# A change to a kernel

A Trainium2 kernel in raw Bass. Each change is traced through the code before it is run; then its result is given, and at the end why.

## The inputs

From the reference program:

~~~python
kernel_name = 'mk_conv_seq_d1_conv_nchw256_r2_f9725c'
_drawn_inputs = setup_inputs
def setup_inputs(seed: int=0):
    np.random.seed(seed)
    _w = jnp.asarray
    def _rec_inputs():
        import jax
        import jax.numpy as jnp
        _gk = jax.random.key(seed)
        x = -0.0002928 + 1 * jax.random.normal(jax.random.fold_in(_gk, 1), (4, 128, 32, 32), jnp.float32)
        return x
    x = _rec_inputs()
    def _L0_conv_setup():
        import jax, jax.numpy as jnp
        import numpy as np
        DIM = 128
        GROUPS = 32
        EPS = 1e-06
        key = jax.random.key(seed)
        ks = jax.random.split(key, 7)
        B, C, H, W = (4, DIM, 32, 32)
        s = 1.0 / np.sqrt(C)
        return {'x': jax.random.normal(ks[0], (B, C, H, W), dtype=jnp.float32), 'gamma': jnp.ones((C,), dtype=jnp.float32), 'beta': jnp.zeros((C,), dtype=jnp.float32), 'w_qkv': jax.random.normal(ks[1], (3 * C, C), dtype=jnp.float32) * s, 'b_qkv': jnp.zeros((3 * C,), dtype=jnp.float32), 'w_proj': jax.random.normal(ks[2], (C, C), dtype=jnp.float32) * s, 'b_proj': jnp.zeros((C,), dtype=jnp.float32)}
    _L0_conv_all = _L0_conv_setup()
    _L0_conv_in = {k: v for k, v in _L0_conv_all.items() if k in ('gamma', 'beta', 'w_qkv', 'b_qkv', 'w_proj', 'b_proj')}
    del _L0_conv_all
    return {'x': x, 'L0_conv_gamma': _L0_conv_in['gamma'], 'L0_conv_beta': _L0_conv_in['beta'], 'L0_conv_w_qkv': _L0_conv_in['w_qkv'], 'L0_conv_b_qkv': _L0_conv_in['b_qkv'], 'L0_conv_w_proj': _L0_conv_in['w_proj'], 'L0_conv_b_proj': _L0_conv_in['b_proj']}
def setup_inputs(seed=0):
    import zlib
    import numpy as np
    out = dict(_drawn_inputs(seed))
    spreads = {'L0_conv_gamma': (1.0, 0.2),
     'L0_conv_beta': (0.0, 0.1),
     'L0_conv_b_qkv': (0.0, 0.1),
     'L0_conv_b_proj': (0.0, 0.1)}
    factors = {}
    for name, (base, spread) in spreads.items():
        noise = np.random.default_rng([zlib.crc32(name.encode()), seed]).standard_normal(out[name].shape)
        drawn = base * np.exp(spread * noise) if base else spread * noise
        out[name] = jnp.asarray(drawn.astype(out[name].dtype))
    for name, factor in factors.items():
        out[name] = (out[name] * factor).astype(out[name].dtype)
    return out
~~~

## The kernel

This version passes the check below. Parts that the changes do not touch are left out, as marked.

~~~python
from contextlib import ExitStack
import math
import concourse.bass as bass
from concourse import mybir
ALU = mybir.AluOpType
ACT = mybir.ActivationFunctionType
F32 = mybir.dt.float32
BF16 = mybir.dt.bfloat16
F16 = mybir.dt.float16
U32 = mybir.dt.uint32
AX_X = mybir.AxisListType.X
P = 128
B = 4
N = 1024
GROUP = 4
EPS = 1e-6
# ... lines 17 to 22 stand in the diff
PT_RING = 6
LAG = 4
LAST = G - 1
LATE = G - 4
Z_BOUND = math.sqrt(GROUP * N)
T_MAX = 2.0
C_PER_A = P * Z_BOUND
V_MAX = 4.0
# ... lines 31 to 37 stand in the diff
LOG2_P = 10
# ... lines 39 to 45 stand in the diff
        def pb(name, shape, dt=F32):
            return ctx.enter_context(nc.psum_tensor(name, shape, dt))
        def sem(name):
            return ctx.enter_context(nc.semaphore(name))
# ... lines 50 to 67 stand in the diff
        a_diag = sb("a_diag", [P, P], BF16)
        w_diag = sb("w_diag", [P, P], BF16)
        warm = sb("warm", [P, HALF], F16)
        zero32 = sb("zero32", [P, P])
        group_avg = sb("group_avg", [P, P])
        group_sum = sb("group_sum", [P, P // GROUP])
        minus_half = sb("minus_half", [P, 1])
        wpT = sb("wpT", [P, P])
        a_raw = sb("a_raw", [P, P])
        w_raw = sb("w_raw", [P, P])
        c_raw = sb("c_raw", [P, 1])
# ... lines 79 to 81 left out
        ct = sb("ct", [P, 1])
        bo = sb("bo", [P, 1])
        a_rowmax = sb("a_rowmax", [P, 1])
        a_max = sb("a_max", [P, 4])
        w_max = sb("w_max", [P, 4])
        a_inv = sb("a_inv", [P, 1])
        w_inv = sb("w_inv", [P, 1])
        a_hi = sb("a_hi", [P, P], F16)
        a_lo = sb("a_lo", [P, P], F16)
        w_hi = sb("w_hi", [P, P], F16)
        w_lo = sb("w_lo", [P, P], F16)
# ... lines 93 to 98 stand in the diff
        var_in = sb("var_in", [P, B])
        neg_mean = sb("neg_mean", [P, B])
        var_eps = sb("var_eps", [P, B])
        rstd = sb("rstd", [P, B])
        rg = sb("rg", [P, B])
        z32 = sb("z32", [P, N])
        z_hi = sb("z_hi", [P, B * N], F16)
        z_lo = sb("z_lo", [P, B * N], F16)
        t_hi = sb("t_hi", [P, B * N], F16)
        t_lo = sb("t_lo", [P, B * N], F16)
        v_hi = sb("v_hi", [P, B * N], F16)
        v_lo = sb("v_lo", [P, B * N], F16)
        row_max = sb("row_max", [P, G])
        exp_bias = sb("exp_bias", [P, G])
        row_sum = sb("row_sum", [P, G])
        rinv = sb("rinv", [P, G])
        probs = sb("probs", [P, RING, N])
        p_hl = sb("p_hl", [P, RING, 2, N], F16)
        ptT = sb("ptT", [P, PT_RING, 2, TILES, P], F16)
        ident16 = sb("ident16", [P, P], F16)
        oT_sb = sb("oT_sb", [P, 2, P])
        w_ident = sb("w_ident", [P, P])
        late_rinv = sb("late_rinv", [P, G - LATE, P])
        out_sb = sb("out_sb", [P, B * N])
# ... lines 123 to 135 stand in the diff
        ginv_ready = sem("ginv_ready")
        gs_ready = sem("gs_ready")
# ... lines 138 to 149 stand in the diff
        wpT_psum = sem("wpT_psum")
        w_psum = sem("w_psum")
        bo_psum = sem("bo_psum")
        araw_ready = sem("araw_ready")
        esc_ready = sem("esc_ready")
        bo_ready = sem("bo_ready")
        ct_ready = sem("ct_ready")
        amax_row = sem("amax_row")
        adiag_ready = sem("adiag_ready")
        wdiag_ready = sem("wdiag_ready")
        amax_psum = sem("amax_psum")
        wmax_psum = sem("wmax_psum")
        craw_ready = sem("craw_ready")
# ... lines 163 to 168 left out
        ainv_ready = sem("ainv_ready")
# ... lines 170 to 172 left out
        wraw_ready = sem("wraw_ready")
        wmax_ready = sem("wmax_ready")
# ... lines 175 to 179 left out
        bn_done = sem("bn_done")
        chan_ready = sem("chan_ready")
        mean_psum = sem("mean_psum")
        dev_ready = sem("dev_ready")
        var_ready = sem("var_ready")
        var_psum = sem("var_psum")
        mean_ready = sem("mean_ready")
        vareps_ready = sem("vareps_ready")
        rstd_ready = sem("rstd_ready")
# ... lines 189 to 194 stand in the diff
        thi_ready = sem("thi_ready")
        tlo_ready = sem("tlo_ready")
        v_psum = sem("v_psum")
        vhi_ready = sem("vhi_ready")
        vlo_ready = sem("vlo_ready")
        scores_ready = sem("scores_ready")
        max_ready = sem("max_ready")
        bias_ready = sem("bias_ready")
# ... lines 203 to 218 left out
        spread_ready = sem("spread_ready")
        out_ready = sem("out_ready")
        stored = sem("stored")
        def stat(b, which):
            return o_ps[:, b, 3 * P + which:3 * P + which + 1] if b < 2 else misc[:, which, 0:1]
        def turned_half(g, which):
            if g == LAST - 2:
                return misc[:, which].bitcast(F16)
# ... lines 227 to 257 stand in the diff
                    sp.wait_ge(phi_ready, g + 1)
                    sp.dma_start(ptT[:, g % PT_RING, 0], p_hl[:, g % RING, 0], transpose=True
                                 ).then_inc(hi_transposed[g % RING], 16)
                if g < LAST - 2:
# ... lines 262 to 274 stand in the diff
            nc.gpsimd.memset(zero32[:], 0.0).then_inc(zeroed, 1)
            pool.wait_ge(zeroed, 1)
            nc.gpsimd.affine_select(out=ident32[:], in_=zero32[:], compare_op=ALU.not_equal, fill=1.0, base=0,
                                    pattern=[[-1, P]], channel_multiplier=1).then_inc(consts, 1)
            def power(b):
                pool.wait_ge(vareps_ready, b + 1)
                nc.gpsimd.tensor_tensor(rstd[:, b:b + 1], var_eps[:, b:b + 1], minus_half[:], ALU.pow
                                        ).then_inc(rstd_ready, 1)
                pool.wait_ge(rstd_ready, b + 1)
                pool.wait_ge(gs_ready, 1)
                nc.gpsimd.tensor_tensor(rg[:, b:b + 1], rstd[:, b:b + 1], gs[:], ALU.mult).then_inc(rg_ready, 1)
            def shift(b):
                pool.wait_ge(rg_ready, b + 1)
                pool.wait_ge(mean_ready, b + 1)
                nc.gpsimd.tensor_tensor(nmr[:, b:b + 1], neg_mean[:, b:b + 1], rg[:, b:b + 1], ALU.mult
# ... lines 290 to 296 stand in the diff
                                        ).then_inc(z_ready, 1)
            def z_high(b, half):
                cols = slice(half * HALF, (half + 1) * HALF)
                pool.wait_ge(z_ready, z_part(b, half))
                nc.gpsimd.tensor_copy(z_hi[:, b * N + half * HALF:b * N + (half + 1) * HALF], z32[:, cols]
# ... lines 302 to 308 stand in the diff
            def p_low(g):
                pool.wait_ge(phi_ready, g + 1)
                wait(pool, lo_transposed[g % RING], 16 * (g // RING))
# ... lines 312 to 329 stand in the diff
            pool.wait_ge(wraw_ready, 1)
            nc.gpsimd.tensor_tensor(w_out[:], w_max[:, 2:3], g_max[:, 1:2], ALU.mult).then_inc(wout_ready, 1)
            nc.gpsimd.tensor_scalar(w_n[:], w_raw[:], w_inv[:], None, ALU.mult).then_inc(wn_ready, 1)
            pool.wait_ge(wn_ready, 1)
            nc.gpsimd.tensor_copy(w_hi[:], w_n[:]).then_inc(whi_ready, 1)
            pool.wait_ge(whi_ready, 1)
            nc.gpsimd.tensor_tensor(w_lo[:], w_n[:], w_hi[:], ALU.subtract).then_inc(w_ready, 1)
            for g in range(G):
                b, s = divmod(g, TILES)
                p_low(g)
                if g == LATE - CT:
                    pool.wait_ge(wout_ready, 1)
                    nc.gpsimd.tensor_scalar(w_ident[:], ident32[:], w_out[:], None, ALU.mult).then_inc(wident_ready, 1)
# ... lines 343 to 345 left out
                if g in (3, 4):
                    normalise(1, g - 3)
                    z_low(1, g - 3)
                if s == 7 and b + 2 < B:
                    power(b + 2)
                    normalise(b + 2, 0)
                if b >= 1 and b + 1 < B:
                    if s == 0:
                        normalise(b + 1, 1)
                    if s in (1, 3):
                        z_high(b + 1, s // 2)
                    if s in (2, 4):
# ... lines 358 to 366 stand in the diff
                nc.scalar.activation(z_hi[:, cols], x_sb[:, cols], ACT.Identity, bias=nmr[:, b:b + 1],
                                     scale=rg[:, b:b + 1]).then_inc(zhi_ready, 1)
            def t_high(b, half):
                act.wait_ge(t_psum, t_part(b, half))
                first = P if b == 0 and half == 0 else 0
                nc.scalar.activation(t_hi[:, b * N + half * HALF + first:b * N + (half + 1) * HALF],
                                     misc[:, half, first:HALF], ACT.Identity, bias=ct[:]).then_inc(thi_ready, 1)
            def v_high(b, half):
                act.wait_ge(v_psum, b * 2 + half + 1)
                nc.scalar.activation(v_hi[:, b * N + half * HALF:b * N + (half + 1) * HALF], misc[:, half],
                                     ACT.Copy).then_inc(vhi_ready, 1)
            def exponentials(g):
                if g == 0:
                    act.wait_ge(esc_ready, 2)
                act.wait_ge(bias_ready, g + 1)
                wait(act, plo_ready, g - RING + 1)
                nc.scalar.activation(probs[:, g % RING], scores[:, g % SLOTS], ACT.Exp, bias=exp_bias[:, g:g + 1],
                                     scale=esc[:], accum_out=row_sum[:, g:g + 1]).then_inc(exp_ready, 1)
            def p_high(g):
# ... lines 386 to 404 stand in the diff
            t_high(0, 0)
            act.wait_ge(amax_safe, 1)
            act.wait_ge(escs_ready, 2)
            nc.scalar.activation(neg_esc[:], a_max[:, 2:3], ACT.Copy, scale=esc_s[:, 1:2]).then_inc(esc_ready, 1)
            nc.scalar.activation(esc[:], a_max[:, 2:3], ACT.Copy, scale=esc_s[:, 0:1]).then_inc(esc_ready, 1)
            t_high(0, 1)
            for g in range(G):
# ... lines 412 to 417 stand in the diff
                if s in (0, 1) and b >= 1:
                    v_high(b, s)
                if g in (3, 4):
                    z_high(1, g - 3)
                if s in (6, 7) and b + 1 < B:
                    t_high(b + 1, s - 6)
            def late_sums(pair):
                act.wait_ge(spread_psum, pair * 2 + 2)
                nc.scalar.activation(late_rinv[:, pair * 2:pair * 2 + 2], misc[:, 0, pair * 2 * P:(pair * 2 + 2) * P],
                                     ACT.Copy).then_inc(spread_ready, 1)
# ... lines 428 to 431 left out
            nc.scalar.activation(ptT[:, (LAST - 1) % PT_RING, 1].rearrange("p k q -> p (k q)"),
                                 turned_half(LAST - 1, 1), ACT.Copy).then_inc(lo_moved, 1)
            act.wait_ge(hi_turned, 2)
            act.wait_ge(pv_ready, LAST - PT_RING + 1)
            act.wait_ge(hi_moved, 1)
            nc.scalar.activation(ptT[:, LAST % PT_RING, 0].rearrange("p k q -> p (k q)"), turned_half(LAST, 0), ACT.Copy
                                 ).then_inc(hi_moved, 1)
            late_sums(1)
# ... lines 440 to 459 stand in the diff
            dve.wait_ge(const_dve, 3)
            nc.vector.tensor_scalar(group_avg[:].rearrange("p (g j) -> p g j", j=GROUP),
# ... lines 462 to 469 stand in the diff
                nc.vector.tensor_scalar(dev[:, b:b + 1], chan_mv[:, b, 0:1], stat(b, 0), None, ALU.subtract
                                        ).then_inc(dev_ready, 1)
                nc.vector.tensor_scalar(neg_mean[:, b:b + 1], stat(b, 0), -1.0, None, ALU.mult
                                        ).then_inc(mean_ready, 1)
                dve.wait_ge(dev_ready, b + 1)
                nc.vector.tensor_scalar(var_in[:, b:b + 1], dev[:, b:b + 1], dev[:, b:b + 1], chan_mv[:, b, 1:2],
                                        ALU.mult, ALU.add).then_inc(var_ready, 1)
            def group_var(b):
                dve.wait_ge(var_psum, b + 1)
                nc.vector.tensor_scalar(var_eps[:, b:b + 1], stat(b, 1), EPS, None, ALU.add
                                        ).then_inc(vareps_ready, 1)
            def t_low(b, half):
                dve.wait_ge(thi_ready, t_part(b, half))
                first = P if b == 0 and half == 0 else 0
                cols = slice(b * N + half * HALF + first, b * N + (half + 1) * HALF)
                nc.vector.scalar_tensor_tensor(out=t_lo[:, cols], in0=misc[:, half, first:HALF], scalar=ct[:],
                                               in1=t_hi[:, cols], op0=ALU.add, op1=ALU.subtract
                                               ).then_inc(tlo_ready, 1)
            def v_low(b, half):
                dve.wait_ge(vhi_ready, b * 2 + half + 1)
                cols = slice(b * N + half * HALF, b * N + (half + 1) * HALF)
                nc.vector.tensor_tensor(v_lo[:, cols], misc[:, half], v_hi[:, cols], ALU.subtract
                                        ).then_inc(vlo_ready, 1)
            def maxima(g):
                dve.wait_ge(scores_ready, g + 1)
                nc.vector.tensor_reduce(row_max[:, g:g + 1], scores[:, g % SLOTS], AX_X, ALU.max
# ... lines 496 to 499 left out
                nc.vector.tensor_scalar(exp_bias[:, g:g + 1], row_max[:, g:g + 1], neg_esc[:],
                                        LOG2_P * math.log(2.0), ALU.mult, ALU.add).then_inc(bias_ready, 1)
# ... lines 502 to 504 left out
            def scale_output(g):
                dve.wait_ge(pv_ready, g + 1)
                dve.wait_ge(rinv_ready, g + 1)
                if g >= LATE:
# ... lines 509 to 511 left out
                    else:
                        dve.wait_ge(out_ready, g - 1)
                    nc.vector.tensor_tensor(oT_sb[:, g % 2], o_ps[:, g % 2, 0:P], late_rinv[:, g - LATE], ALU.mult
# ... lines 515 to 519 left out
                nc.vector.tensor_scalar(oT_sb[:, g % 2], o_ps[:, g % 2, 0:P], rinv[:, g:g + 1], w_out[:],
                                        ALU.mult, ALU.mult).then_inc(oT_ready, 1)
            def add_input(g):
                if g < LATE:
                    dve.wait_ge(turned, g + 1)
                    channels = o_ps[:, g % 2, P:2 * P]
                else:
                    dve.wait_ge(oT_ready, g + 1)
                    channels = oT_sb[:, g % 2]
# ... lines 529 to 536 stand in the diff
            group_mean(0)
            dve.wait_ge(gmax_all, 1)
            nc.vector.tensor_scalar(g_max[:, 1:2], g_max[:, 0:1], G_TINY, None, ALU.max).then_inc(gmax_safe, 1)
            dve.wait_ge(gmax_safe, 1)
            nc.vector.reciprocal(g_inv[:], g_max[:, 1:2]).then_inc(ginv_ready, 1)
            dve.wait_ge(araw_ready, 1)
            nc.vector.tensor_reduce(a_rowmax[:], a_raw[:], AX_X, ALU.max, apply_absolute_value=True
                                    ).then_inc(amax_row, 1)
# ... lines 545 to 547 left out
            nc.vector.tensor_scalar(c_raw[:], scores[:, 0, HALF:HALF + 1], g_inv[:], None, ALU.mult
                                    ).then_inc(craw_ready, 1)
            dve.wait_ge(craw_ready, 1)
            nc.vector.tensor_reduce(c_abs[:], c_raw[:], AX_X, ALU.max, apply_absolute_value=True
# ... lines 552 to 554 left out
            nc.vector.scalar_tensor_tensor(out=a_max[:, 0:1], in0=c_abs[:], scalar=1.0 / C_PER_A, in1=a_rowmax[:],
                                           op0=ALU.mult, op1=ALU.max).then_inc(amax_ready, 1)
            dve.wait_ge(amax_ready, 1)
            nc.vector.tensor_scalar(a_diag[:], ident32[:], a_max[:, 0:1], None, ALU.mult).then_inc(adiag_ready, 1)
            dve.wait_ge(rg_ready, 1)
            dve.wait_ge(mean_ready, 1)
            nc.vector.tensor_scalar(z32[:, 0:HALF], x_sb[:, 0:HALF], neg_mean[:, 0:1], rg[:, 0:1],
                                    ALU.add, ALU.mult).then_inc(z_ready, 1)
            dve.wait_ge(amax_psum, 1)
            nc.vector.tensor_reduce(a_max[:, 1:2], o_ps[:, 1, 0:P], AX_X, ALU.max).then_inc(amax_all, 1)
            dve.wait_ge(amax_all, 1)
            nc.vector.tensor_scalar(a_max[:, 2:3], a_max[:, 1:2], 1.0 / T_MAX, TINY, ALU.mult, ALU.max
                                    ).then_inc(amax_safe, 1)
            dve.wait_ge(amax_safe, 1)
# ... lines 569 to 589 stand in the diff
                done = g - LAG - 1
                if done >= 0:
                    scale_output(done)
                if done >= 1:
                    add_input(done - 1)
                if s == 1 and b >= 1:
                    t_low(b, 1)
                if s in (2, 3) and b >= 1:
                    v_low(b, s - 2)
                if s in (4, 5) and 1 <= b < B - 2:
                    channel_stats(b + 2, s - 4)
# ... lines 601 to 611 left out
                if g == 0:
                    dve.wait_ge(wmax_psum, 1)
                    nc.vector.tensor_reduce(w_max[:, 1:2], o_ps[:, 1, 2 * P:3 * P], AX_X, ALU.max).then_inc(wmax_all, 1)
                    dve.wait_ge(wmax_all, 1)
                    nc.vector.tensor_scalar(w_max[:, 2:3], w_max[:, 1:2], 1.0 / V_MAX, TINY, ALU.mult, ALU.max
                                            ).then_inc(wmax_safe, 1)
                    dve.wait_ge(wmax_safe, 1)
                    nc.vector.reciprocal(w_inv[:], w_max[:, 2:3]).then_inc(winv_ready, 1)
                    t_low(0, 1)
                if g == 1:
                    channel_stats(1, 0)
# ... lines 623 to 630 stand in the diff
                    v_low(0, 1)
                if g in (4, 5):
                    channel_stats(2, g - 4)
            def move(g, which, turned_so_far, moved_so_far, moved):
                dve.wait_ge((hi_turned, lo_turned)[which], turned_so_far)
                wait(dve, moved, moved_so_far)
                dve.wait_ge(pv_ready, g - PT_RING + 1)
# ... lines 638 to 656 left out
        def _(pe):
            def group_mean(b):
                pe.wait_ge(chan_ready, b + 1)
                nc.tensor.matmul(stat(b, 0), group_avg[:], chan_mv[:, b, 0:1], start=True, stop=True
                                 ).then_inc(mean_psum, 1)
            def group_var(b):
                pe.wait_ge(var_ready, b + 1)
# ... lines 664 to 678 stand in the diff
                    cols = slice(first, first + P)
                    dst = misc[:, half, k * P:(k + 1) * P]
                    nc.tensor.matmul(dst, z_hi[:, cols], w_hi[:], start=True, stop=False)
                    nc.tensor.matmul(dst, z_hi[:, cols], w_lo[:], start=False, stop=False)
                    last = nc.tensor.matmul(dst, z_lo[:, cols], w_hi[:], start=False, stop=True)
                last.then_inc(v_psum, 1)
            def score_tile(g):
                b, s = divmod(g, TILES)
                if s == 0:
                    pe.wait_ge(thi_ready, t_part(b, 0) if b else 1)
# ... lines 689 to 702 stand in the diff
                        pe.wait_ge(tlo_ready, t_part(b, 0) if b else 1)
                    last = nc.tensor.matmul(dst, t_lo[:, rows], z_hi[:, cols], start=False, stop=True)
                last.then_inc(scores_ready, 1)
            def values(g):
                b = g // TILES
                if g < LAST - 1:
                    pe.wait_ge(hi_transposed[g % RING], 16 * (g // RING + 1))
                else:
                    pe.wait_ge(hi_moved, g - LAST + 2)
                if g < LATE + 2:
                    wait(pe, out_ready, g - 1)
                else:
                    pe.wait_ge(oT_ready, g - 1)
                def product(weights, v, start, stop):
                    a, b = (v, weights) if g >= LATE else (weights, v)
                    return nc.tensor.matmul(dst, a, b, start=start, stop=stop)
                dst = o_ps[:, g % 2, 0:P]
                for k in range(TILES):
                    if g % TILES == 0 and k % CT == 0:
                        pe.wait_ge(vlo_ready, b * 2 + k // CT + 1)
                    keys = slice(b * N + k * P, b * N + (k + 1) * P)
# ... lines 724 to 730 left out
                for k in range(TILES):
                    keys = slice(b * N + k * P, b * N + (k + 1) * P)
                    last = product(ptT[:, g % PT_RING, 1, k], v_hi[:, keys], False, k == TILES - 1)
                last.then_inc(pv_ready, 1)
            def turn_half(g, which, made, done):
                pe.wait_ge(made, g + 1)
                for k in range(TILES):
                    last = nc.tensor.transpose(turned_half(g, which)[:, k * P:(k + 1) * P],
                                               p_hl[:, g % RING, which, k * P:(k + 1) * P], ident16[:])
                last.then_inc(done, 1)
            def turn(g):
                pe.wait_ge(oT_ready, g + 1)
                nc.tensor.transpose(o_ps[:, g % 2, P:2 * P], oT_sb[:, g % 2], ident32[:]).then_inc(turned, 1)
            def spread(g):
                pe.wait_ge(rinv_ready, g + 1)
                nc.tensor.matmul(misc[:, 0, (g - LATE) * P:(g - LATE + 1) * P], rinv[:, g:g + 1].broadcast_to([P, P]),
                                 w_ident[:], start=True, stop=True).then_inc(spread_psum, 1)
            def warm_up(count):
                for _ in range(count):
                    nc.tensor.matmul(scores[:, 1, 0:HALF], ones16[:], warm[:], start=True, stop=True)
# ... lines 751 to 784 stand in the diff
            nc.tensor.matmul(misc[:, 1, 0:P], a_lo[:], z_hi[:, 0:P], start=False, stop=True).then_inc(t_psum, 1)
            t_products(0, 0)
            for g in range(G):
                b, s = divmod(g, TILES)
                score_tile(g)
                if g == TILES - 2:
                    pe.wait_ge(vlo_ready, 1)
                    group_mean(2)
                if g == 0:
                    pe.wait_ge(wdiag_ready, 1)
                    nc.tensor.matmul(o_ps[:, 1, 2 * P:3 * P], onesb[:], w_diag[:], start=True, stop=True
                                     ).then_inc(wmax_psum, 1)
# ... lines 797 to 805 stand in the diff
                    values(g - LAG)
                if g > LAG:
                    turn(g - LAG - 1)
                if g == 2:
                    pe.wait_ge(w_ready, 1)
                    for half in range(2):
                        pe.wait_ge(tlo_ready, t_part(0, half))
# ... lines 813 to 816 left out
                if g == 3:
                    group_mean(1)
                    pe.wait_ge(bo_ready, 1)
                    for _ in range(KEEP_WARM):
                        nc.tensor.matmul(o_ps[:, 0, 0:HALF], ones16[:], warm[:], start=True, stop=True)
# ... lines 822 to 832 left out
                if s == 7 and b + 1 < B:
                    pe.wait_ge(vareps_ready, min(b + 3, B))
# ... lines 835 to 871 left out
~~~

## The check

Each version is built for the chip and then run in the instruction-level simulator with its race detector on. The run must end, and the outputs must be finite and agree with the reference within bounds. A version can fail by a data race, a semaphore race, a deadlock, NaN or inf, wrong values, a read of memory that it has not written, or a refusal by the build. The simulator fills memory that was never written with NaN and refuses most reads of bytes that still belong to an earlier tile. The race detector takes semaphore waits and drains, with what follows from them, as order. Queue order serves between TensorE's matmuls and transposes, except in the row-tile case below; on another engine it does not order a compute instruction's write after an earlier compute instruction's read, whatever the distance. It also counts as data races, when nothing orders them, two engines on one PSUM bank and 32-partition quadrant, reads included; two matmuls from different row tiles of one tiling mode into one bank and quadrant; and two Pool instructions in which different Q7 cores both read or both write the same 16 partitions, the cores being counted from each operand's start partition. A wait on an engine's compute instruction covers its earlier compute instructions. Most reads of SBUF or PSUM bytes last written under another tensor's name are refused, padding included.

## Change 1, to the kernel above

~~~diff
--- before.py
+++ after.py
@@ -17,6 +17,7 @@
 HALF = 512
 TILES = N // P
 CT = HALF // P
+QUARTER = N // 4
 G = B * TILES
 SLOTS = 2
 RING = 4
@@ -31,7 +32,7 @@
 FIRST_WARM = 6
 SECOND_WARM = 3
 THIRD_WARM = 3
-WARM_UP = 6
+WARM_UP = 5
 KEEP_WARM = 4
 TINY = 1e-30
 G_TINY = 1e-12
@@ -39,7 +40,6 @@
 def attention_block(nc, x, gamma, beta, w_qkv, b_qkv, w_proj, b_proj, out):
     x_d = x.rearrange("b c h w -> b c (h w)")
     out_d = out.rearrange("b c h w -> b c (h w)")
-    col = lambda v: v.rearrange("(c a) -> c a", a=1)
     with ExitStack() as ctx:
         def sb(name, shape, dt=F32):
             return ctx.enter_context(nc.sbuf_tensor(name, shape, dt))
@@ -50,18 +50,16 @@
         x_sb = sb("x_sb", [P, B * N])
         wqkv_sb = sb("wqkv_sb", [P, 3, P])
         wp_sb = sb("wp_sb", [P, P])
-        gamma_c = sb("gamma_c", [P, 1])
-        beta_c = sb("beta_c", [P, 1])
-        g_diag = sb("g_diag", [P, P], BF16)
+        rows = sb("rows", [1, 6 * P])
+        ones_row = sb("ones_row", [1, P])
+        cols = sb("cols", [P, 5])
+        gamma_c, bq_c, beta_c, bv_c, bp_c = (cols[:, i:i + 1] for i in range(5))
         g_max = sb("g_max", [P, 2])
         g_inv = sb("g_inv", [P, 1])
         gs = sb("gs", [P, 1])
         s2 = sb("s2", [P, 1])
         esc_s = sb("esc_s", [P, 2])
         w_out = sb("w_out", [P, 1])
-        bq_c = sb("bq_c", [P, 1])
-        bv_c = sb("bv_c", [P, 1])
-        bp_c = sb("bp_c", [P, 1])
         ident32 = sb("ident32", [P, P])
         ones16 = sb("ones16", [P, P], F16)
         onesb = sb("onesb", [P, P], BF16)
@@ -93,6 +91,7 @@
         esc = sb("esc", [P, 1])
         neg_esc = sb("neg_esc", [P, 1])
         bn = sb("bn", [P, B, 2, 6])
+        bn_first = sb("bn_first", [P, 4, 6])
         bn_seen = sb("bn_seen", [P, 1])
         chan_mv = sb("chan_mv", [P, B, 2])
         dev = sb("dev", [P, B])
@@ -123,13 +122,15 @@
         scores = pb("scores", [P, SLOTS, N])
         o_ps = pb("o_ps", [P, 2, HALF])
         misc = pb("misc", [P, 2, HALF])
-        x_first = [sem("x_first0"), sem("x_first1")]
+        x_first = [sem(f"x_first{i}") for i in range(3)]
         x_rest = [sem(f"x_rest{b}") for b in range(1, B)]
         wqk_loaded = sem("wqk_loaded")
         wv_loaded = sem("wv_loaded")
         wp_loaded = sem("wp_loaded")
-        gcol_loaded = sem("gcol_loaded")
-        gdiag_ready = sem("gdiag_ready")
+        gamma_loaded = sem("gamma_loaded")
+        rows_loaded = sem("rows_loaded")
+        cols_psum = sem("cols_psum")
+        cols_ready = sem("cols_ready")
         gmax_psum = sem("gmax_psum")
         gmax_all = sem("gmax_all")
         gmax_safe = sem("gmax_safe")
@@ -138,12 +139,11 @@
         s2_ready = sem("s2_ready")
         escs_ready = sem("escs_ready")
         wout_ready = sem("wout_ready")
-        c_loaded = sem("c_loaded")
-        o_loaded = sem("o_loaded")
         zeroed = sem("zeroed")
         consts = sem("consts")
         const_dve = sem("const_dve")
         const_warm = sem("const_warm")
+        ones_ready = sem("ones_ready")
         half_ready = sem("half_ready")
         a_psum = sem("a_psum")
         c_psum = sem("c_psum")
@@ -189,6 +189,7 @@
         rg_ready = sem("rg_ready")
         z_ready = sem("z_ready")
         zhi_ready = sem("zhi_ready")
+        zlo_first = sem("zlo_first")
         zlo_ready = sem("zlo_ready")
         z_second = sem("z_second")
         t_psum = sem("t_psum")
@@ -227,31 +228,29 @@
             return scores[:, g % SLOTS, which * HALF:(which + 1) * HALF].bitcast(F16)
         def z_part(b, half):
             return b * 2 + half if b else 1
+        def zlo_part(b, half):
+            return b * 2 + half
         def t_part(b, half):
             return b * 2 + half + 2
         def wait(eng, s, value):
             if value > 0:
                 eng.wait_ge(s, value)
         block = ctx.enter_context(nc.Block())
+        def store(queue, first, tiles):
+            b, s = divmod(first, TILES)
+            queue.wait_ge(out_ready, first + tiles)
+            queue.dma_start(out_d[b, :, s * P:(s + tiles) * P],
+                            out_sb[:, first * P:(first + tiles) * P]).then_inc(stored, 16)
         @block.sync
         def _(sp):
             w_d = w_qkv.rearrange("(t o) c -> o t c", t=3)
-            for half in range(2):
-                cols = slice(half * HALF, (half + 1) * HALF)
-                sp.dma_start(x_sb[:, cols], x_d[0, :, cols]).then_inc(x_first[half], 16)
-            sp.dma_start(wqkv_sb[:, 0:2], w_d[:, 0:2]).then_inc(wqk_loaded, 16)
+            for i, (first, last) in enumerate(((0, HALF), (HALF, HALF + QUARTER), (HALF + QUARTER, N))):
+                sp.dma_start(x_sb[:, first:last], x_d[0, :, first:last]).then_inc(x_first[i], 16)
             sp.dma_start(wp_sb[:], w_proj).then_inc(wp_loaded, 16)
             sp.dma_start(wqkv_sb[:, 2], w_d[:, 2]).then_inc(wv_loaded, 16)
-            sp.dma_start(bv_c[:], col(b_qkv[2 * P:3 * P])).then_inc(o_loaded, 16)
-            sp.dma_start(bp_c[:], col(b_proj)).then_inc(o_loaded, 16)
             sp.wait_ge(wqk_loaded, 16)
             for b in range(1, B):
                 sp.dma_start(x_sb[:, b * N:(b + 1) * N], x_d[b]).then_inc(x_rest[b - 1], 16)
-            def store(first, tiles):
-                b, s = divmod(first, TILES)
-                sp.wait_ge(out_ready, first + tiles)
-                sp.dma_start(out_d[b, :, s * P:(s + tiles) * P],
-                             out_sb[:, first * P:(first + tiles) * P]).then_inc(stored, 16)
             for g in range(G):
                 wait(sp, pv_ready, g - PT_RING + 1)
                 if g < LAST - 1:
@@ -262,13 +261,9 @@
                     sp.wait_ge(plo_ready, g + 1)
                     sp.dma_start(ptT[:, g % PT_RING, 1], p_hl[:, g % RING, 1], transpose=True
                                  ).then_inc(lo_transposed[g % RING], 16)
-                done = g - LAG - CT - 1
-                if done >= 0 and done % CT == 0:
-                    store(done, CT)
-            for first in range(G - 2 * CT, G - CT, CT):
-                store(first, CT)
-            store(G - CT, CT - 1)
-            store(G - 1, 1)
+            store(sp, G - 2 * CT, CT)
+            store(sp, G - CT, CT - 1)
+            store(sp, G - 1, 1)
             sp.wait_ge(stored, 16 * (G // CT + 1))
         @block.gpsimd
         def _(pool):
@@ -290,7 +285,9 @@
                                         ).then_inc(nmr_ready, 1)
             def normalise(b, half):
                 pool.wait_ge(rg_ready, b + 1)
-                pool.wait_ge(zlo_ready, b * 2)
+                if b == 1:
+                    pool.wait_ge(zlo_first, 2)
+                pool.wait_ge(zlo_ready, zlo_part(b - 1, 1))
                 cols = slice(half * HALF, (half + 1) * HALF)
                 nc.gpsimd.tensor_scalar(z32[:, cols], x_sb[:, b * N + half * HALF:b * N + (half + 1) * HALF],
                                         neg_mean[:, b:b + 1], rg[:, b:b + 1], ALU.add, ALU.mult
@@ -302,7 +299,10 @@
                                       ).then_inc(zhi_ready, 1)
             def z_low(b, half):
                 to = slice(b * N + half * HALF, b * N + (half + 1) * HALF)
-                pool.wait_ge(z_ready, z_part(b, half))
+                if b == 0:
+                    pool.wait_ge(z_second, 1)
+                else:
+                    pool.wait_ge(z_ready, z_part(b, half))
                 pool.wait_ge(zhi_ready, b * 2 + half + 1)
                 nc.gpsimd.tensor_tensor(z_lo[:, to], z32[:, half * HALF:(half + 1) * HALF], z_hi[:, to],
                                         ALU.subtract).then_inc(zlo_ready, 1)
@@ -312,18 +312,23 @@
                 nc.gpsimd.tensor_tensor(p_hl[:, g % RING, 1], probs[:, g % RING], p_hl[:, g % RING, 0],
                                         ALU.subtract).then_inc(plo_ready, 1)
             pool.wait_ge(ginv_ready, 1)
-            nc.gpsimd.tensor_tensor(gs[:], gamma_c[:], g_inv[:], ALU.mult).then_inc(gs_ready, 1)
+            pool.wait_ge(cols_ready, 1)
+            nc.gpsimd.tensor_tensor(gs[:], gamma_c, g_inv[:], ALU.mult).then_inc(gs_ready, 1)
             pool.wait_ge(half_ready, 1)
             power(0)
             shift(0)
             nc.gpsimd.tensor_scalar(z32[:, HALF:N], x_sb[:, HALF:N], neg_mean[:, 0:1], rg[:, 0:1],
                                     ALU.add, ALU.mult).then_inc(z_second, 1)
+            pool.wait_ge(craw_ready, 1)
+            pool.wait_ge(ainv_ready, 1)
+            nc.gpsimd.tensor_tensor(ct[:], c_raw[:], a_inv[:], ALU.mult).then_inc(ct_ready, 1)
             pool.wait_ge(gmax_safe, 1)
             nc.gpsimd.tensor_tensor(s2[:], g_max[:, 1:2], g_max[:, 1:2], ALU.mult).then_inc(s2_ready, 1)
             pool.wait_ge(s2_ready, 1)
             nc.gpsimd.tensor_scalar(esc_s[:, 0:1], s2[:], 1.0 / math.sqrt(P), None, ALU.mult).then_inc(escs_ready, 1)
             nc.gpsimd.tensor_scalar(esc_s[:, 1:2], s2[:], -1.0 / math.sqrt(P), None, ALU.mult
                                     ).then_inc(escs_ready, 1)
+            z_low(0, 1)
             pool.wait_ge(wmax_ready, 1)
             nc.gpsimd.tensor_scalar(w_diag[:], ident32[:], w_max[:, 0:1], None, ALU.mult).then_inc(wdiag_ready, 1)
             pool.wait_ge(winv_ready, 1)
@@ -358,9 +363,13 @@
                         z_low(b + 1, s // 2 - 1)
         @block.scalar
         def _(act):
-            act.dma_start(gamma_c[:], col(gamma)).then_inc(gcol_loaded, 16)
-            act.dma_start(bq_c[:], col(b_qkv[0:P])).then_inc(c_loaded, 16)
-            act.dma_start(beta_c[:], col(beta)).then_inc(c_loaded, 16)
+            w_d = w_qkv.rearrange("(t o) c -> o t c", t=3)
+            row = lambda v: v.rearrange("(a c) -> a c", a=1)
+            act.dma_start(rows[:, 0:P], row(gamma)).then_inc(gamma_loaded, 16)
+            act.dma_start(rows[:, P:4 * P], row(b_qkv)).then_inc(rows_loaded, 16)
+            act.dma_start(wqkv_sb[:, 0:2], w_d[:, 0:2]).then_inc(wqk_loaded, 16)
+            act.dma_start(rows[:, 4 * P:5 * P], row(beta)).then_inc(rows_loaded, 16)
+            act.dma_start(rows[:, 5 * P:6 * P], row(b_proj)).then_inc(rows_loaded, 16)
             def z_high(b, half):
                 act.wait_ge(nmr_ready, b + 1)
                 cols = slice(b * N + half * HALF, b * N + (half + 1) * HALF)
@@ -386,19 +395,19 @@
                 act.wait_ge(exp_ready, g + 1)
                 wait(act, hi_transposed[g % RING], 16 * (g // RING))
                 nc.scalar.activation(p_hl[:, g % RING, 0], probs[:, g % RING], ACT.Copy).then_inc(phi_ready, 1)
+            act.wait_ge(cols_psum, 1)
+            nc.scalar.activation(cols[:], o_ps[:, 1, 2 * P:2 * P + 5], ACT.Copy).then_inc(cols_ready, 1)
             act.wait_ge(a_psum, 1)
             nc.scalar.activation(a_raw[:], scores[:, 0, 0:P], ACT.Copy).then_inc(araw_ready, 1)
             act.wait_ge(wpT_psum, 1)
             nc.scalar.activation(wpT[:], scores[:, 1, HALF + P:HALF + 2 * P], ACT.Copy).then_inc(wpT_ready, 1)
+            act.wait_ge(w_psum, 1)
+            nc.scalar.activation(w_raw[:], o_ps[:, 0, P:2 * P], ACT.Copy).then_inc(wraw_ready, 1)
             z_high(0, 0)
             act.wait_ge(ainv_ready, 1)
             act.wait_ge(araw_ready, 1)
             nc.scalar.activation(a_hi[:], a_raw[:], ACT.Copy, scale=a_inv[:]).then_inc(ahi_ready, 1)
             z_high(0, 1)
-            act.wait_ge(craw_ready, 1)
-            nc.scalar.activation(ct[:], c_raw[:], ACT.Copy, scale=a_inv[:]).then_inc(ct_ready, 1)
-            act.wait_ge(w_psum, 1)
-            nc.scalar.activation(w_raw[:], o_ps[:, 0, P:2 * P], ACT.Copy).then_inc(wraw_ready, 1)
             act.wait_ge(t_psum, 1)
             act.wait_ge(ct_ready, 1)
             nc.scalar.activation(t_hi[:, 0:P], misc[:, 1, 0:P], ACT.Identity, bias=ct[:]).then_inc(thi_ready, 1)
@@ -412,6 +421,9 @@
                 b, s = divmod(g, TILES)
                 exponentials(g)
                 p_high(g)
+                done = g - LAG - CT - 1
+                if done >= 0 and done % CT == 0:
+                    store(act, done, CT)
                 if g == 1:
                     v_high(0, 0)
                     v_high(0, 1)
@@ -440,20 +452,18 @@
         @block.vector
         def _(dve):
             def channel_stats(b, half):
-                if b == 0:
-                    dve.wait_ge(x_first[half], 16)
-                else:
-                    dve.wait_ge(x_rest[b - 1], 16)
+                dve.wait_ge(x_rest[b - 1], 16)
                 nc.vector.bn_stats(bn[:, b, half, :], x_sb[:, b * N + half * HALF:b * N + (half + 1) * HALF]
                                    ).then_inc(bn_done, 1)
                 if half == 1:
-                    dve.wait_ge(bn_done, b * 2 + 2)
+                    dve.wait_ge(bn_done, b * 2 + 4)
                     nc.vector.tensor_copy(bn_seen[:], bn[:, b, half, 0:1])
                     nc.vector.bn_aggr(chan_mv[:, b], bn[:, b].rearrange("p a f -> p (a f)")).then_inc(chan_ready, 1)
             nc.vector.memset(minus_half[:], -0.5).then_inc(half_ready, 1)
             nc.vector.memset(ones16[:], 1.0).then_inc(const_dve, 1)
             nc.vector.memset(warm[:], 0.0).then_inc(const_warm, 1)
             nc.vector.memset(onesb[:], 1.0).then_inc(const_dve, 1)
+            nc.vector.memset(ones_row[:], 1.0).then_inc(ones_ready, 1)
             dve.wait_ge(consts, 1)
             nc.vector.tensor_reduce(group_sum[:], ident32[:].rearrange("p (g j) -> p g j", j=GROUP),
                                     AX_X, ALU.add).then_inc(const_dve, 1)
@@ -462,8 +472,6 @@
                                     group_sum[:].unsqueeze(2).broadcast_to([P, P // GROUP, GROUP]),
                                     1.0 / GROUP, None, ALU.mult).then_inc(const_dve, 1)
             nc.vector.tensor_copy(ident16[:], ident32[:]).then_inc(ident16_ready, 1)
-            dve.wait_ge(gcol_loaded, 16)
-            nc.vector.tensor_scalar(g_diag[:], ident32[:], gamma_c[:], None, ALU.mult).then_inc(gdiag_ready, 1)
             def group_mean(b):
                 dve.wait_ge(mean_psum, b + 1)
                 dve.wait_ge(chan_ready, b + 1)
@@ -529,8 +537,13 @@
                 cols = slice(g * P, (g + 1) * P)
                 nc.vector.scalar_tensor_tensor(out=out_sb[:, cols], in0=channels, scalar=bo[:],
                                                in1=x_sb[:, cols], op0=ALU.add, op1=ALU.add).then_inc(out_ready, 1)
-            channel_stats(0, 0)
-            channel_stats(0, 1)
+            for i in range(4):
+                if i != 1:
+                    dve.wait_ge(x_first[max(i - 1, 0)], 16)
+                nc.vector.bn_stats(bn_first[:, i, :], x_sb[:, i * QUARTER:(i + 1) * QUARTER]).then_inc(bn_done, 1)
+            dve.wait_ge(bn_done, 4)
+            nc.vector.tensor_copy(bn_seen[:], bn_first[:, 3, 0:1])
+            nc.vector.bn_aggr(chan_mv[:, 0], bn_first[:].rearrange("p a f -> p (a f)")).then_inc(chan_ready, 1)
             dve.wait_ge(gmax_psum, 1)
             nc.vector.tensor_reduce(g_max[:, 0:1], scores[:, 1, HALF:HALF + P], AX_X, ALU.max,
                                     apply_absolute_value=True).then_inc(gmax_all, 1)
@@ -569,21 +582,18 @@
             nc.vector.reciprocal(a_inv[:], a_max[:, 2:3]).then_inc(ainv_ready, 1)
             dve.wait_ge(z_ready, 1)
             dve.wait_ge(zhi_ready, 1)
-            nc.vector.tensor_tensor(z_lo[:, 0:HALF], z32[:, 0:HALF], z_hi[:, 0:HALF], ALU.subtract
-                                    ).then_inc(zlo_ready, 1)
+            nc.vector.tensor_tensor(z_lo[:, 0:P], z32[:, 0:P], z_hi[:, 0:P], ALU.subtract).then_inc(zlo_first, 1)
             dve.wait_ge(ahi_ready, 1)
             nc.vector.scalar_tensor_tensor(out=a_lo[:], in0=a_raw[:], scalar=a_inv[:], in1=a_hi[:],
                                            op0=ALU.mult, op1=ALU.subtract).then_inc(a_ready, 1)
-            dve.wait_ge(z_second, 1)
-            dve.wait_ge(zhi_ready, 2)
-            nc.vector.tensor_tensor(z_lo[:, HALF:N], z32[:, HALF:N], z_hi[:, HALF:N], ALU.subtract
-                                    ).then_inc(zlo_ready, 1)
+            nc.vector.tensor_tensor(z_lo[:, P:HALF], z32[:, P:HALF], z_hi[:, P:HALF], ALU.subtract
+                                    ).then_inc(zlo_first, 1)
+            dve.wait_ge(wraw_ready, 1)
+            nc.vector.tensor_reduce(w_max[:, 0:1], w_raw[:], AX_X, ALU.max, apply_absolute_value=True
+                                    ).then_inc(wmax_ready, 1)
             dve.wait_ge(thi_ready, 1)
             nc.vector.scalar_tensor_tensor(out=t_lo[:, 0:P], in0=misc[:, 1, 0:P], scalar=ct[:], in1=t_hi[:, 0:P],
                                            op0=ALU.add, op1=ALU.subtract).then_inc(tlo_ready, 1)
-            dve.wait_ge(wraw_ready, 1)
-            nc.vector.tensor_reduce(w_max[:, 0:1], w_raw[:], AX_X, ALU.max, apply_absolute_value=True
-                                    ).then_inc(wmax_ready, 1)
             t_low(0, 0)
             for g in range(G):
                 b, s = divmod(g, TILES)
@@ -623,8 +633,8 @@
                     channel_stats(1, 1)
                 if g == 2:
                     dve.wait_ge(bo_psum, 1)
-                    dve.wait_ge(o_loaded, 32)
-                    nc.vector.tensor_tensor(bo[:], bp_c[:], o_ps[:, 0, 0:1], ALU.add).then_inc(bo_ready, 1)
+                    dve.wait_ge(cols_ready, 1)
+                    nc.vector.tensor_tensor(bo[:], bp_c, o_ps[:, 0, 0:1], ALU.add).then_inc(bo_ready, 1)
                 if g == 3:
                     group_var(1)
                     v_low(0, 0)
@@ -664,15 +674,18 @@
                 nc.tensor.matmul(stat(b, 1), group_avg[:], var_in[:, b:b + 1], start=True, stop=True
                                  ).then_inc(var_psum, 1)
             def t_products(b, half):
-                pe.wait_ge(zlo_ready, b * 2 + half + 1)
+                if b or half:
+                    pe.wait_ge(zlo_ready, zlo_part(b, half))
                 if b == 0 and half == 1:
                     pe.wait_ge(tlo_ready, 1)
                 first = P if b == 0 and half == 0 else 0
                 cols = slice(b * N + half * HALF + first, b * N + (half + 1) * HALF)
                 dst = misc[:, half, first:HALF]
                 nc.tensor.matmul(dst, a_hi[:], z_hi[:, cols], start=True, stop=False)
-                nc.tensor.matmul(dst, a_hi[:], z_lo[:, cols], start=False, stop=False)
-                nc.tensor.matmul(dst, a_lo[:], z_hi[:, cols], start=False, stop=True).then_inc(t_psum, 1)
+                nc.tensor.matmul(dst, a_lo[:], z_hi[:, cols], start=False, stop=False)
+                if b == 0 and half == 0:
+                    pe.wait_ge(zlo_first, 2)
+                nc.tensor.matmul(dst, a_hi[:], z_lo[:, cols], start=False, stop=True).then_inc(t_psum, 1)
             def v_products(b, half):
                 for k in range(CT):
                     first = b * N + (half * CT + k) * P
@@ -689,14 +702,19 @@
                 else:
                     pe.wait_ge(tlo_ready, t_part(b, s // CT))
                 wait(pe, exp_ready, g - SLOTS + 1)
-                if s == 0:
-                    pe.wait_ge(zlo_ready, b * 2 + 2 if b else 1)
+                if s == 0 and b:
+                    pe.wait_ge(zlo_ready, zlo_part(b, 1))
                 rows = slice(g * P, (g + 1) * P)
                 for half in range(2):
-                    if g == 0 and half == 1:
-                        pe.wait_ge(zlo_ready, 2)
                     cols = slice(b * N + half * HALF, b * N + (half + 1) * HALF)
                     dst = scores[:, g % SLOTS, half * HALF:(half + 1) * HALF]
+                    if g == 0 and half == 1:
+                        pe.wait_ge(zhi_ready, 2)
+                        nc.tensor.matmul(dst, t_hi[:, rows], z_hi[:, cols], start=True, stop=False)
+                        nc.tensor.matmul(dst, t_lo[:, rows], z_hi[:, cols], start=False, stop=False)
+                        pe.wait_ge(zlo_ready, 1)
+                        last = nc.tensor.matmul(dst, t_hi[:, rows], z_lo[:, cols], start=False, stop=True)
+                        continue
                     nc.tensor.matmul(dst, t_hi[:, rows], z_hi[:, cols], start=True, stop=False)
                     nc.tensor.matmul(dst, t_hi[:, rows], z_lo[:, cols], start=False, stop=False)
                     if s == 0 and half == 0:
@@ -751,34 +769,41 @@
             pe.wait_ge(const_warm, 1)
             pe.wait_ge(const_dve, 1)
             warm_up(FIRST_WARM)
-            pe.wait_ge(const_dve, 2)
-            pe.wait_ge(gdiag_ready, 1)
-            nc.tensor.matmul(scores[:, 1, HALF:HALF + P], onesb[:], g_diag[:], start=True, stop=True
+            pe.wait_ge(ones_ready, 1)
+            pe.wait_ge(gamma_loaded, 16)
+            nc.tensor.matmul(scores[:, 1, HALF:HALF + P], ones_row[:], rows[:, 0:P], start=True, stop=True
                              ).then_inc(gmax_psum, 1)
+            pe.wait_ge(rows_loaded, 48)
+            for i, of in enumerate((0, 1, 4, 3, 5)):
+                last = nc.tensor.matmul(o_ps[:, 1, 2 * P + i:2 * P + i + 1], rows[:, of * P:(of + 1) * P],
+                                        ones_row[:, 0:1], start=True, stop=True)
+            last.then_inc(cols_psum, 1)
             warm_up(SECOND_WARM)
             pe.wait_ge(wqk_loaded, 16)
-            pe.wait_ge(c_loaded, 32)
-            nc.tensor.matmul(scores[:, 0, HALF:HALF + 1], wqkv_sb[:, 1], bq_c[:], start=True, stop=False)
+            pe.wait_ge(cols_ready, 1)
+            nc.tensor.matmul(scores[:, 0, HALF:HALF + 1], wqkv_sb[:, 1], bq_c, start=True, stop=False)
             pe.wait_ge(const_dve, 4)
             group_mean(0)
             nc.tensor.matmul(scores[:, 0, 0:P], wqkv_sb[:, 0], wqkv_sb[:, 1], start=True, stop=True
                              ).then_inc(a_psum, 1)
             group_var(0)
             pe.wait_ge(araw_ready, 1)
-            nc.tensor.matmul(scores[:, 0, HALF:HALF + 1], a_raw[:], beta_c[:], start=False, stop=True
+            nc.tensor.matmul(scores[:, 0, HALF:HALF + 1], a_raw[:], beta_c, start=False, stop=True
                              ).then_inc(c_psum, 1)
             pe.wait_ge(consts, 1)
             pe.wait_ge(wp_loaded, 16)
             pe.wait_ge(gmax_all, 1)
             nc.tensor.transpose(scores[:, 1, HALF + P:HALF + 2 * P], wp_sb[:], ident32[:]).then_inc(wpT_psum, 1)
-            warm_up(THIRD_WARM)
-            pe.wait_ge(adiag_ready, 1)
-            nc.tensor.matmul(o_ps[:, 1, 0:P], onesb[:], a_diag[:], start=True, stop=True).then_inc(amax_psum, 1)
+            pe.wait_ge(vareps_ready, 1)
             pe.wait_ge(wpT_ready, 1)
             pe.wait_ge(wv_loaded, 16)
             nc.tensor.matmul(o_ps[:, 0, P:2 * P], wqkv_sb[:, 2], wpT[:], start=True, stop=True).then_inc(w_psum, 1)
+            warm_up(THIRD_WARM)
+            pe.wait_ge(const_dve, 2)
+            pe.wait_ge(adiag_ready, 1)
+            nc.tensor.matmul(o_ps[:, 1, 0:P], onesb[:], a_diag[:], start=True, stop=True).then_inc(amax_psum, 1)
             warm_up(WARM_UP)
-            pe.wait_ge(zlo_ready, 1)
+            pe.wait_ge(zlo_first, 1)
             pe.wait_ge(a_ready, 1)
             nc.tensor.matmul(misc[:, 1, 0:P], a_hi[:], z_hi[:, 0:P], start=True, stop=False)
             nc.tensor.matmul(misc[:, 1, 0:P], a_hi[:], z_lo[:, 0:P], start=False, stop=False)
@@ -797,9 +822,8 @@
                     t_products(0, 1)
                 if g == 1:
                     pe.wait_ge(wraw_ready, 1)
-                    pe.wait_ge(o_loaded, 32)
-                    nc.tensor.matmul(o_ps[:, 0, 0:1], w_raw[:], beta_c[:], start=True, stop=False)
-                    nc.tensor.matmul(o_ps[:, 0, 0:1], wpT[:], bv_c[:], start=False, stop=True).then_inc(bo_psum, 1)
+                    nc.tensor.matmul(o_ps[:, 0, 0:1], w_raw[:], beta_c, start=True, stop=False)
+                    nc.tensor.matmul(o_ps[:, 0, 0:1], wpT[:], bv_c, start=False, stop=True).then_inc(bo_psum, 1)
                 if g >= LAG:
                     if g == LAG + 1:
                         pe.wait_ge(vareps_ready, 2)
~~~

### Trace

1. Hunks in order.
 - QUARTER is 256, WARM_UP goes from 6 to 5, and `col` is removed.
 - `rows` [1,768], `ones_row` [1,128] and `cols` [128,5] replace five column tiles and `g_diag`. `bn_first` [128,4,6] is new.
 - Semaphores: `x_first` has three; `gamma_loaded`, `rows_loaded`, `cols_psum`, `cols_ready`, `ones_ready`, `zlo_first` are new.
 - `zlo_part` and a shared `store` are added. SP loads x in three pieces and gives up the mid-loop stores and the q/k weights.
 - Pool: new waits in `normalise` and `z_low`, plus `ct` and `z_low(0, 1)`.
 - ACT: row DMAs, the `cols` copy, `w_raw` earlier, mid-loop stores.
 - DVE: four quarter statistics, a split first `z_lo`, an earlier `w_max`.
 - PE: K=1 matmuls for gamma and `cols`, reordered t products, score tile 0 split, the w product before the a maximum.

2. Do the columns hold the right vectors? `rows` holds gamma at 0, `b_qkv` at blocks 1 to 3, beta at 4, `b_proj` at 5. The loop takes `(0, 1, 4, 3, 5)`, giving gamma, bq, beta, bv, bp, which matches the unpacking. Each matmul has K=1, lhsT [1,128], rhs [1,1], output [128,1], fp32 into PSUM. `rows_loaded` gets 3 × 16 = 48 and is awaited at exactly its total, so no partial mix can meet it. `ones_row` is covered by `ones_ready`, gamma by `gamma_loaded` 16.

3. Five `start=True` matmuls share one bank: is an earlier column lost? The Trainium skill's PSUM page says `first_mm` clears bits, not data, and the other columns stay readable. None accumulates, so all five survive. They use one row tile at partition 0.

4. Bank conflicts around these. `cols` sits in `o_ps` bank 1. ACT reads it after `cols_psum`; meanwhile PE warms up in `scores[:, 1, 0:HALF]`, another bank. PE's next bank 1 write is the `a_diag` product, well after `pe.wait_ge(cols_ready, 1)`. The gamma product is in the upper half of scores slot 1, which DVE reads; the wpT transpose into that bank waits `gmax_all`.

5. The w product writes `o_ps[:, 0, P:2 * P]`, the bank of `stat(0, …)`. Could DVE still be reading the variance? `pe.wait_ge(vareps_ready, 1)` precedes the product, and that increment sits on the read itself; the mean reads came earlier on DVE. ACT then reads bank 0 for `w_raw`, and the next printed PE write to bank 0, at g=1, waits `wraw_ready`.

6. Can the new order lock up? ACT waits `w_psum` before `z_high(0, 0)`. PE needs wpT (ACT's preceding copy), `wv_loaded` and `vareps_ready`. The DVE line calling `group_var(0)` is left out. DVE later waits `rg_ready`, which needs it, and the only left-out gaps before that are ahead of `a_diag`. What DVE waits for on the printed lines there (`gmax_psum`, `araw_ready`, `mean_psum`) and `c_psum` are all issued by PE before the vareps wait. Pool needs `cols_ready`, ACT's first compute. No cycle appears.

7. Pool's `ct` waits `craw_ready` and `ainv_ready`. DVE reaches `a_inv` after `amax_psum`, and PE posts that after the w product; neither needs `ct`. `z_low(0, 1)` then waits `z_second` and `zhi_ready` 2; ACT gives the second before it blocks on `t_psum` and `ct_ready`. ACT's a_hi comes between and needs `ainv_ready` only. Readers of `ct`: ACT waits `ct_ready`, and DVE follows through `thi_ready`.

8. The `zlo_ready` counts. `z_low(0, 1)` makes 1; batch 1 makes 2 and 3; batch 2 makes 4 and 5; batch 3 makes 6 and 7. `zlo_part` gives 1; 2, 3; 4, 5; 6, 7. All increments are now Pool's. `normalise(1, …)` overwrites z32: its left half was read by DVE (`zlo_first` 2), its right half by Pool (`zlo_ready` 1). For b=2 it asks 3, the last low part of batch 1. All agree.

9. PE's use of z at the start. The first t group waits `zlo_first` 1 and `a_ready`; DVE waited `zhi_ready` 1 before that, so `z_hi[:, 0:HALF]` is ordered. `t_products(0, 0)` waits `zlo_first` 2 before its z_lo product; this also covers half 0 of score tile 0. Half 1 waits `zhi_ready` 2, then `zlo_ready` 1, each before its operand. Its t_lo comes after the `tlo_ready` wait in half 0, since that branch has s=0 and half=0. `continue` leaves `last` set. The product order changes but each group keeps one start and one stop. `t_products(0, 1)` overwrites misc bank 1 after `tlo_ready` 1, whose DVE read followed ACT's.

10. Statistics. i=0 waits piece 0, i=1 lies inside it, i=2 waits piece 1 (512 to 768), i=3 waits piece 2. `bn_done` reaches 4, then batch 1 asks 1·2+4 = 6, batch 2 asks 8, batch 3 asks 10; each is met by two more increments. Four equal counts of 256 aggregate in the same 6-wide form, and `bn_first` is fully written before `bn_aggr`.

11. Stores on ACT, at g = 9, 13, …, 29, done = 0, 4, …, 20. At g=9 the wait is `out_ready` 4. DVE makes the fourth in its iteration 9 by `add_input(3)`, at the head of that iteration, which needs `turn(3)` from PE iteration 8, and `scale_output(4)` needs `values(4)` there as well. PE iteration 8 needs exponential 6 and earlier; SP's transposes need p_high(4). ACT has already issued `exponentials(9)` and `p_high(9)`. What follows the store, `v_high(1, 1)`, serves DVE after `add_input`. At g=13, `scale_output(8)` needs `vlo_ready` 4 from `v_high` at g=8 and 9, already issued. At g=29, done=20 likewise needs only `add_input(23)`. The ACT wait is met.

12. Store total: six on ACT, three on SP (24 to 27, 28 to 30, 31), nine in all. SP awaits 16 × 9 = 144, the full total, so two queues on one semaphore cannot meet it early.

13. Names: `cols` and `rows` are assigned inside helper functions only, on the printed lines; the old SP-level `cols` is gone, so the outer tiles stay visible in the ACT and PE bodies. `w_d` is defined anew in ACT. `gamma_c` and its kin are access patterns passed without `[:]`. All uses on printed lines match. The ACT queue does no transpose, so X-bar streams stay on SP alone.

14. Remaining order: DVE's `w_max` reduce waits `wraw_ready`, and Pool's `w_diag` follows `wmax_ready`. PE's later `wmax` product in `o_ps` bank 1 therefore follows DVE's `a_max` read, which a wait on DVE's later increment covers. `onesb` is covered by `const_dve` 2, moved before its first use.

15. Weighing: no fault was found on the printed lines. The riskiest new access is PE's write to `o_ps` bank 0 beside DVE's statistics read, closed by `pe.wait_ge(vareps_ready, 1)`; next is ACT's in-loop store wait, closed by `add_input` standing at the head of DVE's iteration. The forecast is a pass, with left-out lines as the remaining doubt.

Verdict before the run: it passes the check (chance of passing: 85 in 100).

### Result

The version passed the check. It also gave the right result on a Trainium2 chip.

## Why change 1 passed

A near version failed with a data race:

~~~text
PsumBankConflict: PSUM bank conflict (core 0): PE WRITE(o_ps) and the earlier DVE READ(o_ps) both use PSUM bank 4, partitions 0-31, and nothing orders them: the earlier instruction is DVE instruction #22 and engine PE is only synchronized with DVE instructions through #18.
Prior Instruction I-722 : DVE TensorScalarPtr wait:S[var_psum]>=1 out=[dt.float32@var_eps_set:[[4, 128], [1, 1]]] in=[dt.float32@o_ps_set+385:[[1024, 128], [1, 1]], 0.000001] op0=AluOpType.add reverse0=False op1=AluOpType.bypass reverse1=False apply_transpose=False is_tensor_scalar_addr=False is_scalar_tensor_tensor=False is_tensor_tensor_scan=False negate_second_output=False  update:S[vareps_ready]++1
[cut]
~~~

From that version to this one:

~~~diff
--- before.py
+++ after.py
@@ -795,4 +795,5 @@
             pe.wait_ge(gmax_all, 1)
             nc.tensor.transpose(scores[:, 1, HALF + P:HALF + 2 * P], wp_sb[:], ident32[:]).then_inc(wpT_psum, 1)
+            pe.wait_ge(vareps_ready, 1)
             pe.wait_ge(wpT_ready, 1)
             pe.wait_ge(wv_loaded, 16)
~~~

The weakest place is the product `nc.tensor.matmul(o_ps[:, 0, P:2 * P], wqkv_sb[:, 2], wpT[:], ...)`. It writes the bank in which DVE reads `stat(0, 1)`, column 3·128 + 1 = 385. Before the change it stood after `pe.wait_ge(adiag_ready, 1)`. DVE's `group_var(0)` call is not printed, but it must precede `dve.wait_ge(rg_ready, 1)`, and the only gaps before that lie ahead of `a_diag`, so that wait covered the read. The change moves the product ahead of it.

`pe.wait_ge(vareps_ready, 1)` restores the order, because that increment sits on the reading instruction.

The near version lacks exactly this line. Its message gives the earlier access as a DVE read of `o_ps_set+385` with `vareps_ready` as its update, in bank 4: `scores` fills banks 0 to 3, so `o_ps` begins at 4. The PE instruction's identity is cut, but on the printed lines only this product fits: it is the one PE write to that bank between the variance product, which the read waited for, and `pe.wait_ge(adiag_ready, 1)`, which covers the read. PE was synchronized only through DVE #18, short of #22. Disjoint columns do not help: the check's rule and the Trainium skill's PSUM page both go by bank and 32-partition quadrant, and the page records wrong reads and an error status for such collisions. The near version on a chip: not run.

The trace in hindsight. The forecast was right. Step 5 decided it: it found the w product beside DVE's variance read in one `o_ps` bank and closed it with `pe.wait_ge(vareps_ready, 1)`, the line the near version lacks. Step 6 rested in part on left-out lines, though it bounded where `group_var(0)` can stand; the passing run settles that nothing there locks up. Two details are false. Step 6 counts `araw_ready` among the semaphores that PE issues; ACT's copy increments it, after `a_psum`, which PE issues before the vareps wait, so the conclusion stands. Step 7 says a_hi "needs `ainv_ready` only"; ACT also waits `araw_ready`, which its own earlier copy increments, so the conclusion stands. The store counts recount correctly: six on ACT, three on SP, 16 × 9 = 144. The in-loop store waits, named as the second risk, are settled by the run.

To carry over. When a matmul is moved ahead of a wait, check which other-engine reads of the same PSUM bank and quadrant that wait was covering, even at different columns, and find the wait that now covers them.
